# A change to a kernel

A Trainium2 kernel in raw Bass. Each change is traced through the code before it is run; then its result is given, and at the end why.

## The inputs

The reference program's inputs, by name, type and shape:

~~~text
x: float32 [2048, 512]
adj: float32 [2048, 2048]
L0_gnn_adj_scaling_factor: float32 []
L0_gnn_weight: float32 [512, 512]
L0_gnn_wgt_alpha: float32 []
L0_gnn_act_alpha: float32 []
L0_gnn_act_alpha2: float32 []
L1_gnn_W1: float32 [512, 64]
L1_gnn_W2: float32 [64, 64]
L1_gnn_W3: float32 [512, 64]
L1_gnn_U1_0: float32 [512, 512]
L1_gnn_U1_1: float32 [512, 512]
L1_gnn_U2_0: float32 [512, 512]
L1_gnn_U2_1: float32 [512, 512]
L1_gnn_gamma: float32 [512]
L1_gnn_beta: float32 [512]
~~~

## The kernel

This version passes the check below. Parts that the changes do not touch are left out, as marked.

~~~python
import numpy as np
import concourse.bass as bass
from concourse import mybir
from contextlib import ExitStack
F32, F16, I32 = mybir.dt.float32, mybir.dt.float16, mybir.dt.int32
ALU, ACT, AX = mybir.AluOpType, mybir.ActivationFunctionType, mybir.AxisListType
P = 128
N, D, DA = 2048, 512, 64
T = N // P
KC = D // P
G = 4
NG = T // G
CH = 512
NC = N // CH
ROUND = 12582912.0
# ... lines 16 to 43 left out
R_FIRST = 9
R_LATE = 4
R_BEHIND = ((0, 1, 1, 1), (1, 3, 4, 3))
# ... lines 47 to 50 left out
def diffusion(s, g):
    first = R_FIRST + sum(R_BEHIND[s][:g]) + s * (T - R_LATE)
    return [divmod(first + j, T) for j in range(R_BEHIND[s][g])]
# ... lines 54 to 61 left out
class Chain:
    def __init__(self, eng, sem, base=0):
        self.eng, self.sem, self.base, self.n = eng, sem, base, 0
    def __call__(self, ins, behind=0):
        self.n += 1
        ins.then_inc(self.sem, 1)
        self.eng.wait_ge(self.sem, self.base + self.n - behind)
    def free(self, ins):
        self.n += 1
        ins.then_inc(self.sem, 1)
def build(nc, x, adjT, scal, w, W1T, W2, W3, U10, U11, U20, U21, gamma, beta, out):
    ctx = ExitStack()
    with ctx:
# ... lines 75 to 92 left out
        E = sb("E", [P, 2 * G, N], F32)
# ... lines 94 to 97 left out
        AT, ET = turns[:, 0, :, :, :], turns[:, 1, :, :, :]
# ... lines 99 to 121 left out
        sc = sb("sc", [P, 32], F32)
# ... lines 123 to 156 left out
        wq = E[:, 7, 0:N // 2].bitcast(F16).rearrange("p (k d) -> p k d", k=KC)
# ... lines 158 to 160 left out
        w_raw = ET[:, :, :, :].rearrange("p h t c -> p (h t c)").bitcast(F32).rearrange("p (k d) -> p k d", k=KC)
# ... lines 162 to 167 left out
        (s_const, s_ident, s_scal, s_win, s_uin, s_wsmall, s_gb, s_vmean, s_wstat, s_wvar, s_lnvar, s_quantw, s_wscale,
         s_uscaled, s_upart_h, s_upart_l, s_lnpow, s_xq, s_xqT, s_xqTc, s_mm1, s_mm1r, s_sup, s_w12, s_wpk) = [sem(n) for n in (
            "s_const", "s_ident", "s_scal", "s_win", "s_uin", "s_wsmall", "s_gb", "s_vmean", "s_wstat", "s_wvar", "s_lnvar",
            "s_quantw", "s_wscale", "s_uscaled", "s_upart_h", "s_upart_l", "s_lnpow", "s_xq", "s_xqT", "s_xqTc",
            "s_mm1", "s_mm1r", "s_sup", "s_w12", "s_wpk")]
# ... lines 173 to 195 left out
        c_dve, c_act = sem("c_dve"), sem("c_act")
# ... lines 197 to 230 left out
        def _(sp):
            sp.dma_start(w_raw, weights_src(w)).then_inc(s_win, 16)
            sp.dma_start(sc[:, 0:4], scal.partition_broadcast(P)).then_inc(s_scal, 16)
# ... lines 234 to 333 left out
            def r_span(rs, a, b):
# ... lines 335 to 337 left out
                else:
                    with sp.Fori(a, b, 2) as t:
# ... lines 340 to 376 left out
            def pairs(s, g):
                last = s == 1 and g == NG - 1
                if last:
# ... lines 380 to 385 left out
                for i in range(G):
# ... lines 387 to 394 left out
                    if last and i == 1:
# ... lines 396 to 398 left out
                    if last and i == 2:
# ... lines 400 to 427 left out
        def _(pool):
# ... lines 429 to 438 left out
            for m, v in ((ident, 1.0), (id_sw, SW), (ident32, 1.0), (minus, -1.0), (minus_e, -1.0 / SE)):
                q.affine_select(out=m[:, :], in_=m[:, :], compare_op=ALU.not_equal, fill=v, base=0,
# ... lines 441 to 447 left out
            q.tensor_tensor(sc[:, 11:12], sc[:, 10:11], powc[:, 0, 0:1], ALU.pow).then_inc(s_wscale, 1)
# ... lines 449 to 457 left out
            def u_lo(n):
                pool.wait_ge(s_upart_h, n + 1)
                q.tensor_tensor(u_parts[n][:, :, 1, :], u_raw, u_parts[n][:, :, 0, :],
                                ALU.subtract).then_inc(s_upart_l, 1)
# ... lines 462 to 466 left out
            def x_lo(n, halves):
                pool.wait_ge(s_xf, n + 1)
                pool.wait_ge(s_xh, n + 1)
                q.tensor_tensor(halves[:, 1, :], XF[:, :], halves[:, 0, :], ALU.subtract).then_inc(s_xl, 1)
            def pk_lo(n, s, t, before, count):
# ... lines 472 to 474 left out
                q.tensor_tensor(Plz[0:DA, i], PKf[0:DA, :], Phh[0:DA, i], ALU.subtract).then_inc(s_pklo, 1)
                pool.wait_ge(s_pklo, 2 * n + 1 + OPEN)
                q.tensor_tensor(Khl[DA:P, s, i], PKf[DA:P, :], Khl[DA:P, s, i], ALU.subtract).then_inc(s_pklo, 1)
                pool.wait_ge(s_pklo, 2 * n + 2 + OPEN)
            def v_lo(m, halves=VHL):
                pool.wait_ge(s_vh, m + 1)
                q.tensor_tensor(halves[:, 1, :], RT[:, :], halves[:, 0, :], ALU.subtract).then_inc(s_vl, 1)
            def of(halves, t):
                return halves[:, bass.ds(t, 1), :, :].rearrange("p o h d -> p (o h) d")
            def l0(t):
                pool.wait_ge(s_var, t + 1)
                q.tensor_tensor(sc[:, 14:15], sc[:, 13:14], powc[:, 0, 0:1], ALU.pow).then_inc(s_pow, 1)
# ... lines 487 to 496 left out
            with pool.Fori(2, T) as t:
# ... lines 498 to 509 left out
            def r_span(rs, a, b):
                with pool.Fori(a, b) as t:
                    r_sum(rs, t, a >= T - R_LATE)
            def post(t, last=False):
                if last:
# ... lines 515 to 517 left out
                q.tensor_tensor(XHL[:, 1, :], WF[:, :], XHL[:, 0, :], ALU.subtract).then_inc(s_wl, 1)
                if not last:
# ... lines 520 to 545 left out
        def _(pe):
            mm, tr = nc.tensor.matmul, nc.tensor.transpose
            pe.wait_ge(s_ident, 10)
            pe.wait_ge(s_const, 4)
            pe.wait_ge(s_vmean, 1)
            mm(LB[0][:, 0:2], mean_w[:, :], sc[:, 5:7], start=True, stop=True).then_inc(s_wstat, 1)
            pe.wait_ge(s_wsmall, 48)
            for k in range(KC):
                i = mm(LB[1][:, k * DA:(k + 1) * DA], w1t[:, k * P:(k + 1) * P], w2s, start=True, stop=True)
            i.then_inc(s_w12, 1)
            pe.wait_ge(s_quantw, 1)
            banks = (AB, RB)
            def xq_transposed(b, i):
                t = b * G + i
                pe.wait_ge(s_xq, b + 1)
                pe.wait_ge(s_xqTc, max(t - 1, 0) + OPEN)
                for k in range(KC):
                    ins = tr(TB[i % 2][:, :].bitcast(F16)[:, k * P:(k + 1) * P], xq[b % 2][:, i, k * P:(k + 1) * P], ident[:, :])
                ins.then_inc(s_xqT, 1)
            def xq_product(b, i):
                t = b * G + i
                pe.wait_ge(s_xqTc, t + 1 + OPEN)
                pe.wait_ge(s_mm1r, max(t - 1, 0) + OPEN)
                for k in range(KC):
                    ins = mm(banks[i % 2][:, :], XT[:, i % 2, k, :], wq[:, k, :], start=(k == 0), stop=(k == KC - 1))
                ins.then_inc(s_mm1, 1)
            for b in range(NG):
                xq_transposed(b, 0)
                for i in range(1, G):
                    xq_transposed(b, i)
                    xq_product(b, i - 1)
                xq_product(b, G - 1)
            def adj_product_hi(t, h):
                pe.wait_ge(s_ah, t + 1)
                pe.wait_ge(s_x1, t)
                for j in range(T):
                    mm(AB[:, :], turns[:, h, 0, j, :], sup[:, j, :], start=(j == 0), stop=False)
            def adj_product_lo(t, h, n=None):
                pe.wait_ge(s_al, t + 1)
                for j in range(T):
                    if j == T // 4 and n is not None:
                        x_halves_turned(n)
                    mm(AB[:, :], turns[:, h, 1, j, :], sup[:, j, :], start=False, stop=(j == T - 1))
                pe.wait_ge(s_part, t + 1)
                mm(LB[0][:, 0:1], key_sums[:, h, :], powc[:, 1, 0:1], start=True, stop=True).then_inc(s_mm2, 1)
            def three(dst, hi, lo, whi, wlo, first=True, last=True):
                n = 0
                for a, b in ((hi, whi), (lo, whi), (hi, wlo)):
                    for k in range(KC):
                        i = mm(dst, a(k), b(k), start=(first and n == 0), stop=(last and n == 3 * KC - 1))
                        n += 1
                return i
            xh, xl = (lambda k: XT[:, 0, k, :]), (lambda k: XT[:, 1, k, :])
            def turned(bank, src):
                for k in range(KC):
                    i = mm(bank[:, k * P:(k + 1) * P], src(k), ident32[:, :], is_transpose=True,
                           start=(k == 0), stop=(k == KC - 1), skip_group_check=True)
                return i
            def less(bank, hi, unit):
                return mm(bank[:, :], unit[:, :], hi, start=False, stop=True, skip_group_check=True)
            def x_halves_turned(n):
                pe.wait_ge(s_pkc, n + OPEN)
                pe.wait_ge(s_xh, n + 1)
                pe.wait_ge(s_xl, n + 1 + OPEN)
                for h in range(2):
                    for k in range(KC):
                        c = h * KC + k
                        i = tr(XB[:, :].bitcast(F16)[:, c * P:(c + 1) * P],
                               XR[:, bass.ds(n, 1), h, k * P:(k + 1) * P].rearrange("p o d -> p (o d)"), ident[:, :])
                i.then_inc(s_xT, 1)
            def x_turned(n):
                pe.wait_ge(s_pkc, T + OPEN)
                pe.wait_ge(s_wf, n - T + OPEN)
                pe.wait_ge(s_xf, n + 1)
                turned(XB, lambda k: XF[:, k * P:(k + 1) * P]).then_inc(s_xT, 1)
            def x_rest(n):
                pe.wait_ge(s_xTh, n - T + 1)
                less(XB, XT[:, 0, :, :].rearrange("p k c -> p (k c)"), minus).then_inc(s_xTs, 1)
            def pk_product(n, bank):
                three(bank[:, 0:P], lambda k: WPK[:, k, 0, :], lambda k: WPK[:, k, 1, :], xh, xl).then_inc(s_pk, 1)
            def post0(n):
                pe.wait_ge(s_xTc, n + 1)
                pe.wait_ge(s_ue, n + OPEN)
# ... lines 629 to 634 stand in the diff
                pk_product(n, XB)
                pe.wait_ge(s_ue, n + OPEN)
                three(UB[:, :], xh, xl, lambda k: U10p[:, k, 0, :], lambda k: U10p[:, k, 1, :]).then_inc(s_u, 1)
                pe.wait_ge(s_ve, n + OPEN)
                three(RB[:, :], xh, xl, lambda k: U11p[:, k, 0, :], lambda k: U11p[:, k, 1, :]).then_inc(s_v, 1)
            pe.wait_ge(s_sup, NG)
            adj_product_hi(0, 0)
# ... lines 642 to 648 stand in the diff
                post0(t - 1)
            with pe.Fori(1, T - 1, 2) as odd:
                layer0(odd, 1)
                layer0(odd + 1, 0)
            layer0(T - 1, 1)
            x_halves_turned(T - 1)
            post0_last(T - 1)
            def logits_chunk(s, gq, t, c):
                m = NC * (t + s * T) + c
                if gq or isinstance(t, int):
                    pe.wait_ge(s_lc, m - 1 + OPEN)
                elif c >= 2:
                    pe.wait_ge(s_lc, NC * t + c - 1 + OPEN)
                else:
                    pe.wait_ge(s_lc, NC * t + OPEN)
                keys = Khl[:, s, c * CH:(c + 1) * CH]
                mm(LB[c % 2][:, :], Phh[:, bass.ts(t, P)], keys, start=True, stop=False)
                mm(LB[c % 2][:, :], Plz[:, bass.ts(t, P)], keys, start=False, stop=True).then_inc(s_lf, 1)
            def logits(s, g):
                pe.wait_ge(s_pklo, 2 * T * (s + 1) + OPEN)
                if s + g == 0:
                    pe.wait_ge(s_x1, T)
                if g == 0:
                    r = s * (T - R_LATE)
                    if s:
                        pe.wait_ge(s_xf, 2 * T)
                    for t in range(G):
                        for c in range(NC):
                            logits_chunk(s, s * NG, t, c)
                            n = 2 * (NC * t + c)
                            if s == 0 and n == R_HI - 2:
                                pe.wait_ge(s_vl, T + OPEN)
                            r_products(0, r, r % 2, (AB, RB)[r % 2], n, n + 2)
                    return
                with pe.Fori(g * G, g * G + G) as t:
                    for c in range(NC):
                        logits_chunk(s, s * NG + g, t, c)
            def r_products(rs, t, odd, bank, a, b):
                r = t + rs * T
                vs = XR if rs else VR
                if rs and isinstance(t, int) and t == 0 and a == 0:
                    pe.wait_ge(s_vr, 16)
                    pe.wait_ge(s_vl, 2 * T - 1 + OPEN)
                for k in range(a, b):
                    if rs and isinstance(t, int) and t == 0 and k == R_HI - 2:
                        pe.wait_ge(s_vl, 2 * T + OPEN)
                    if k == 0:
                        pe.wait_ge(s_atinh[odd], 8 * r - 8 * odd + 16)
                    if k == R_HI:
                        pe.wait_ge(s_atinl, 16 * r + 16)
                    j = k // 2 if k < R_HI else k - R_HI
                    if k < R_HI:
                        i = mm(bank[:, :], at_hi[odd][:, j, :], vs[:, j, k % 2, :], start=(k == 0), stop=False)
                    else:
                        i = mm(bank[:, :], AT[:, 1, j, :], vs[:, j, 0, :], start=False, stop=(k == R_ALL - 1))
                    if k == R_HI - 1:
                        i.then_inc(s_rh, 1)
                    if k == R_ALL - 1:
                        i.then_inc(s_r, 1)
            def bank_free(s, c):
                kind, t = BANK_USES[s][c - 2]
                if kind == "r":
                    pe.wait_ge(s_re, t + 1 + OPEN)
                elif s == 0:
                    pe.wait_ge(s_xf, t + T + 1)
                else:
                    pe.wait_ge(s_ue, t + 2 * T + 1 + OPEN)
            def r_one(rs, t):
                woven = rs == 0 and t in (0, T - R_LATE)
                if not woven:
                    pe.wait_ge(s_re, t - 1 + rs * T + OPEN)
                r_products(rs, t, t % 2, (AB, RB)[t % 2], R_HI if woven else 0, R_ALL)
            def r_span(rs, a, b):
                with pe.Fori(a, b, 2) as t:
                    if a != T - R_LATE + 1:
                        pe.wait_ge(s_re, t - 1 + rs * T + OPEN)
                    r_products(rs, t, 1, RB, 0, R_ALL)
                    pe.wait_ge(s_re, t + rs * T + OPEN)
                    r_products(rs, t + 1, 0, AB, 0, R_ALL)
            def e_turned(qq, slot, c):
# ... lines 729 to 747 left out
            def u_product(t):
# ... lines 749 to 754 left out
                three(UB[:, :], xh, xl, lambda k: UW[:, k, 0, :], lambda k: UW[:, k, 1, :], first=False).then_inc(s_u, 1)
# ... lines 756 to 850 left out
        def _(act):
# ... lines 852 to 862 left out
            def support_out(t):
                act.wait_ge(s_mm1, t + 1 + OPEN)
                a(to_round[:, t, :], (AB, RB)[t % 2][:, :], ACT.Copy, scale=sc[:, 22:23]).then_inc(s_mm1r, 1)
            def support_rounded(b):
                tiles = slice(G * b, G * b + G)
                act.wait_ge(s_lifted, b + 1)
                a(sup[:, tiles, :], to_round[:, tiles, :], ACT.Copy, bias=-ROUND).then_inc(s_sup, 1)
# ... lines 870 to 911 left out
            def post0(t, last=False):
                if last:
# ... lines 914 to 917 left out
                if not last:
# ... lines 919 to 924 left out
                if not last:
# ... lines 926 to 937 left out
            with act.Fori(2, T - 1) as t:
# ... lines 939 to 998 left out
            def r_span(rs, a, b):
                late = a >= T - R_LATE
                with act.Fori(a, b, 2) as t:
# ... lines 1002 to 1049 left out
                e_lo(qq, 2)
                e_hi(qq, 3)
                if post:
                    xT_hi(t - 1 + T)
                if ahead:
                    act.wait_ge(s_tf, NC * (qq + 1) + OPEN)
                    logits_out(qq + 2 * G, slot, (0, 1))
                e_lo(qq, 3)
                if more:
                    e_hi(qq + 1, 0)
                if post:
                    xT_lo(t - 1 + T)
                    post_out(t - 1)
                if more:
                    e_lo(qq + 1, 0)
                    e_hi(qq + 1, 1)
                if post:
                    w_out(t - 1)
                if ahead:
                    logits_out(qq + 2 * G, slot, (2, 3))
                    if s:
                        squared(qq + 2 * G, slot)
                a_out(s, g, t, slot, bank_of(s, g, R_BEHIND[s][g] + i))
                if more:
                    e_lo(qq + 1, 1)
                    e_hi(qq + 1, 2)
                if post:
                    pk(t - 1 + T, 1, t - 1, UB)
            def group_start(s, g):
                t, rows = G * g, diffusion(s, g)
                if s == 0 and g:
                    xT_hi(t - 1 + T)
                    xT_lo(t - 1 + T)
                    post_out(t - 1)
                    w_out(t - 1)
                    if g < NG - 1:
                        terms(s, g + 1, range(early(g + 1)))
                    pk(t - 1 + T, 1, t - 1, UB)
                for j, (rs, r) in enumerate(rows):
                    r_out(rs, r, bank_of(s, g, j), half=(j < len(rows) - 1))
                    if s and j == 0 and 0 < g < NG - 1:
                        terms(s, g + 1, range(early(g + 1)))
                e_hi(t + s * T, 0)
                e_hi(t + s * T, 1)
            def pairs(s, g):
                for i in range(G):
                    tile(s, g, i)
            def last_post():
                xT_hi(2 * T - 1)
                xT_lo(2 * T - 1)
                pk(2 * T - 1, 1, T - 1, UB)
                w_out(T - 1)
                post_out(T - 1)
            step_order(0, logits, terms, r_one, r_span, group_start, pairs, last_post)
            step_order(1, logits, terms, r_one, r_span, group_start, pairs, last_post)
        @block.vector
        def _(dve):
            v = nc.vector
            ch = Chain(dve, c_dve)
            dve.wait_ge(s_win, 16)
            for k in range(KC):
                i = v.bn_stats(st6[:, k, :], w_raw[:, k, :])
            ch(i)
            ch(v.bn_aggr(sc[:, 16:18], st6[:, :, :].rearrange("p a b -> p (a b)")))
            ch(v.tensor_tensor(sc[:, 6:7], sc[:, 16:17], sc[:, 16:17], ALU.mult))
            ch(v.tensor_tensor(sc[:, 6:7], sc[:, 6:7], sc[:, 17:18], ALU.add))
            dve.wait_ge(s_scal, 16)
            v.tensor_copy(sc[:, 5:6], sc[:, 16:17]).then_inc(s_vmean, 1)
            dve.wait_ge(s_wstat, 1)
            NW = D * D
            ch(v.tensor_copy(sc[:, 7:9], LB[0][:, 0:2]))
            ch(v.tensor_tensor(sc[:, 9:10], sc[:, 7:8], sc[:, 7:8], ALU.mult))
            ch(v.tensor_tensor(sc[:, 9:10], sc[:, 8:9], sc[:, 9:10], ALU.subtract))
            v.tensor_scalar(sc[:, 10:11], sc[:, 9:10], NW / (NW - 1.0), None, ALU.mult).then_inc(s_wvar, 1)
            ch(v.reciprocal(sc[:, 18:22], sc[:, 0:4]))
            ch(v.tensor_scalar(sc[:, 22:23], sc[:, 2:3], 1.0 / 15, None, ALU.mult))
            ch(v.tensor_scalar(sc[:, 23:24], sc[:, 1:2], 1.0 / 7, None, ALU.mult))
            ch(v.tensor_scalar(sc[:, 24:25], sc[:, 3:4], 1.0 / (15 * SA), sc[:, 0:1], ALU.mult, ALU.mult))
            ch(v.tensor_tensor(sc[:, 24:25], sc[:, 24:25], sc[:, 18:19], ALU.mult))
            dve.wait_ge(s_wscale, 1)
# ... lines 1130 to 1137 stand in the diff
                    (ch if i == G - 1 else ch.free)(v.bn_stats(st6[:, i, :], x_all[:, G * b + i, :]))
                for i in range(G):
                    (ch if i == G - 1 else ch.free)(v.bn_aggr(mv[:, G * b + i, :], st6[:, i, :]))
                tiles = slice(G * b, G * b + G)
                v.tensor_scalar(rstd[:, tiles], mv[:, tiles, 1], EPS, None, ALU.add).then_inc(s_lnvar, 1)
            ch.free(v.memset(pre[:, :, :, :], 0.0))
            ch.free(v.memset(ge[:, :, :], 0.0))
            ch(v.memset(flag[:, :], 0.0))
            def quantise_x(b):
                tiles = slice(G * b, G * b + G)
                dve.wait_ge(s_lnpow, b + 1)
                for i in range(G):
                    t = G * b + i
                    (ch if i == G - 1 else ch.free)(v.tensor_scalar(
                        to_round[:, t, :], x_all[:, t, :], mv[:, t, 0:1], rstd[:, t:t + 1], ALU.subtract, ALU.mult))
                u = to_round[:, tiles, :]
                ch(v.tensor_scalar(u, u, 0.0, sc[:, 20:21], ALU.max, ALU.mult))
                ch(v.tensor_scalar(u, u, 1.0, 15.0, ALU.min, ALU.mult))
                if b >= 2:
                    dve.wait_ge(s_xqT, G * (b - 1) + OPEN)
                else:
                    dve.wait_ge(s_quantw, 1)
                v.tensor_scalar(xq[b % 2], u, ROUND, ROUND, ALU.add, ALU.subtract).then_inc(s_xq, 1)
            def quantise_support(b):
                tiles = slice(G * b, G * b + G)
                dve.wait_ge(s_mm1r, G * (b + 1) + OPEN)
                u = to_round[:, tiles, :]
                ch(v.tensor_scalar(u, u, sc[:, 23:24], 0.0, ALU.mult, ALU.max))
                ch(v.tensor_scalar(u, u, sc[:, 21:22], 15.0, ALU.mult, ALU.mult))
                if b < NG - 1:
                    v.tensor_scalar(u, u, 15.0, ROUND, ALU.min, ALU.add).then_inc(s_lifted, 1)
                else:
                    ch(v.tensor_scalar(u, u, 15.0, ROUND, ALU.min, ALU.add))
                    v.tensor_scalar(sup[:, tiles, :], u, ROUND, None, ALU.subtract).then_inc(s_sup, 1)
            def wpk_parts(ct):
                dve.wait_ge(s_w12, 1)
                ct(v.tensor_scalar(AD[:, 0:KC * DA], LB[1][:, 0:KC * DA], SW, None, ALU.mult))
                ct(v.tensor_scalar(AD[:, KC * DA:2 * KC * DA], w3s.rearrange("p k d -> p (k d)"), SW, None, ALU.mult))
                for wi in range(2):
                    src = AD[:, wi * KC * DA:(wi + 1) * KC * DA].rearrange("p (k c) -> p k c", k=KC)
                    c = slice(wi * DA, (wi + 1) * DA)
                    v.tensor_copy(WPK[:, :, 0, c], src).then_inc(s_wpk, 1)
                    dve.wait_ge(s_wpk, 2 * wi + 1)
                    v.tensor_tensor(WPK[:, :, 1, c], src, WPK[:, :, 0, c], ALU.subtract).then_inc(s_wpk, 1)
            def adj_sums(t):
                dve.wait_ge(s_raw, 16 * t + 16)
                v.tensor_reduce(key_sums[:, t % 2, :], raw[:, t % 2, :].rearrange("p (j c) -> p c j", j=T), AX.X,
                                ALU.add).then_inc(s_part, 1)
            def adj_lo(t):
                dve.wait_ge(s_ah, t + 1)
                v.scalar_tensor_tensor(turns[:, t % 2, 1, :, :].rearrange("p t c -> p (t c)"), raw[:, t % 2, :], SA,
                                       turns[:, t % 2, 0, :, :].rearrange("p t c -> p (t c)"), ALU.mult,
# ... lines 1190 to 1204 stand in the diff
                dve.wait_ge(s_diag, t)
                ct(v.tensor_tensor(own, raw[:, t % 2, bass.ts(t, P)], ident32[:, :], ALU.add))
                dve.wait_ge(s_diagout, 16 * t)
# ... lines 1208 to 1218 stand in the diff
                ct(v.tensor_scalar(sc[:, 25:26], LB[0][:, 0:1], 2.0, 1.0, ALU.mult, ALU.add))
                ct(v.tensor_scalar(sc[:, 25:26], sc[:, 25:26], 1e-12, SA, ALU.max, ALU.mult))
                v.scalar_tensor_tensor(X1T, AB[:, :], sc[:, 24:25], x_all[:, t, :], ALU.mult, ALU.add).then_inc(s_x1, 1)
                dve.wait_ge(s_x1, t + 1)
                ct(v.bn_stats(st6[:, 0, :], X1T))
                ct.free(v.reciprocal(rinv[:, bass.ds(t, 1)], sc[:, 25:26]))
                ct(v.bn_aggr(mv[:, 0, :], st6[:, 0, :]))
                v.tensor_scalar(sc[:, 13:14], mv[:, 0, 1:2], EPS, None, ALU.add).then_inc(s_var, 1)
                dve.wait_ge(s_pow, t + 1)
# ... lines 1228 to 1237 stand in the diff
            layer0(T - 1, True)
            base -= 3
            base += per0 * T
            def row(k):
                return g4[:, k, :]
            def pair(k):
                return g4[:, k:k + 2, :]
            junk = [WS[:, :].bitcast(mybir.dt.bfloat16)[:, h * N:(h + 1) * N] for h in range(2)]
            def s_of(e, t, k, op):
                return v.scalar_tensor_tensor(junk[t % 2], e, g4[:, k, t:t + 1], e, op, ALU.mult,
                                              accum_out=g4[:, F_, t:t + 1])
            def both(k):
                return g4[:, k:k + 1, :].broadcast_to([P, 2, G])
            def bisect(e, t):
                c = slice(t, t + 1)
                lo, hi, u, f, tgt, a1, a2 = (g4[:, k, c] for k in (LO, HI, U, F_, TGT, A1, A2))
                v.memset(lo, E_LOW)
                v.memset(hi, E_TOP)
                v.drain()
                with dve.Fori(0, BISECT):
                    v.tensor_tensor(u, lo, hi, ALU.add)
                    v.drain()
                    v.tensor_scalar(u, u, 0.5, None, ALU.mult)
                    v.drain()
                    s_of(e, t, U, ALU.is_ge)
                    v.drain()
                    v.tensor_tensor(a1, f, tgt, ALU.is_ge)
                    v.drain()
                    v.tensor_tensor(a2, a1, u, ALU.mult)
                    v.scalar_tensor_tensor(u, a1, 2 * E_TOP, u, ALU.mult, ALU.add)
                    v.drain()
                    v.tensor_tensor(lo, lo, a2, ALU.max)
                    v.tensor_tensor(hi, hi, u, ALU.min)
                    v.drain()
                v.tensor_copy(g4[:, THR, c], lo)
                v.drain()
            def rank_equals(e, t):
                thr, rest, a2 = g4[:, THR, t:t + 1], g4[:, A1, t:t + 1], g4[:, A2, t:t + 1]
                s_of(e, t, THR, ALU.is_gt)
                v.reciprocal(a2, thr)
                v.drain()
                v.tensor_tensor(rest, g4[:, TGT, t:t + 1], g4[:, F_, t:t + 1], ALU.subtract)
                v.drain()
                v.tensor_tensor(rest, rest, a2, ALU.mult)
                v.drain()
                v.tensor_scalar(rest, rest, 1.0, None, ALU.add)
                c16 = WS[:, :].bitcast(F16)
                cnt = [c16[:, 0:N], c16[:, N:2 * N]]
                v.tensor_scalar(cnt[0], e, thr, None, ALU.is_equal)
                v.drain()
                def running(bufs, k, size):
                    sh = 1
                    while sh < size:
                        a, b = bufs[k], bufs[1 - k]
                        v.tensor_tensor(b[:, :, sh:], a[:, :, sh:], a[:, :, :size - sh], ALU.add)
                        v.tensor_copy(b[:, :, :sh], a[:, :, :sh])
                        v.drain()
                        k, sh = 1 - k, 2 * sh
                    return k
                k = running([u.rearrange("p (b r) -> p b r", r=RUN) for u in cnt], 0, RUN)
                runs = cnt[k].rearrange("p (b r) -> p b r", r=RUN)
                free = [cnt[1 - k][:, h * (N // RUN):(h + 1) * (N // RUN)].unsqueeze(1) for h in range(2)]
                v.tensor_copy(free[0], runs[:, :, RUN - 1].unsqueeze(1))
                v.drain()
                before = free[running(free, 0, N // RUN)][:, 0, :N // RUN - 1]
                v.tensor_tensor(runs[:, 1:, :], runs[:, 1:, :], before.unsqueeze(2).broadcast_to([P, N // RUN - 1, RUN]),
                                ALU.add)
                v.drain()
                v.tensor_scalar(cnt[k], cnt[k], rest, None, ALU.is_ge)
                v.drain()
                v.scalar_tensor_tensor(cnt[k], e, thr, cnt[k], ALU.is_equal, ALU.mult)
                v.drain()
                v.scalar_tensor_tensor(e, cnt[k], 1.0, e, ALU.is_lt, ALU.mult)
                v.drain()
            def slots_of(g):
                first = (g % 2) * G
                return [(first + t, t) for t in range(G)], bass.ds(first, G)
            def largest(g, gq, ct, part):
                for slot, t in slots_of(g)[0][part]:
                    dve.wait_ge(s_lc, NC * G * gq + NC * (t + 1) + OPEN)
# ... lines 1318 to 1327 left out
            def first_guess(g, gq, ct):
                tiles, sl = slots_of(g)
                def moments():
# ... lines 1331 to 1338 left out
                    ct(v.scalar_tensor_tensor(row(VAR), row(MSQ), 1.0 / N, row(A1), ALU.mult, ALU.subtract))
# ... lines 1340 to 1352 left out
            def search(g, gq, ct):
# ... lines 1354 to 1356 left out
                if s == 0:
# ... lines 1358 to 1361 left out
                    ct.free(v.tensor_tensor(row(LNU), row(LNU), row(MEAN), ALU.subtract))
# ... lines 1363 to 1366 left out
                for it in range(SEARCH_N):
# ... lines 1368 to 1379 left out
                    ct(v.tensor_tensor(row(D_), row(F_), row(TGT), ALU.subtract))
                    ct.free(v.copy_predicated(pair(HI), gi2[:, 0:2, :], pair(U)))
                    ct(v.copy_predicated(pair(LO), gi2[:, 2:4, :], pair(U)))
                    if it == 0:
# ... lines 1384 to 1389 left out
                        ct(v.scalar_tensor_tensor(row(A1), row(A1), 0.0, row(A2), ALU.min, ALU.subtract))
                        ct(v.scalar_tensor_tensor(row(A1), row(A1), -1.0, row(U), ALU.mult, ALU.mult))
                        ct(v.tensor_tensor(row(U), row(A1), row(B0), ALU.min))
                    elif it < SEARCH_N - 1:
                        ct(v.tensor_tensor(g4[:, DU:WD + 1, :], g4[:, U:DHI + 1, :], g4[:, UP:DLO + 1, :], ALU.subtract))
# ... lines 1395 to 1399 left out
                        ct(v.tensor_tensor(pair(S0), g4[:, U:LO + 1:LO - U, :], pair(S0), ALU.subtract))
# ... lines 1401 to 1419 left out
            def settle(g, gq, ct):
# ... lines 1421 to 1432 left out
                for slot, t in tiles:
                    ct(v.tensor_scalar(WS[:, :], E[:, slot, :], g4[:, HI, t:t + 1], None, ALU.subtract))
# ... lines 1435 to 1448 left out
                ct.free(v.tensor_tensor(h8[:, :, :], pre[:, 0, :, 9:], many(THR), ALU.subtract))
# ... lines 1450 to 1507 left out
            start = base
            for s in range(2):
                SEARCH_N = SEARCH[s]
                for g in range(NG):
                    ct = Chain(dve, c_dve, start)
# ... lines 1513 to 1529 left out
            ch = Chain(dve, c_dve, start)
            dve.wait_ge(s_gb, 32)
            for b, (t0, t1) in enumerate(FIN):
# ... lines 1533 to 1537 left out
                ch.free(v.tensor_tensor(x1, x1, wide(bet), ALU.add))
# ... lines 1539 to 1544 left out
                for t in range(k):
                    ch(v.bn_stats(st6[:, t, :], y[:, t, :]))
                for t in range(k):
                    ch(v.bn_aggr(mv[:, t0 + t, :], st6[:, t, :]))
                v.tensor_scalar(frs[:, t0:t1], mv[:, t0:t1, 1], EPS * SV * SV, None, ALU.add).then_inc(s_fvar, 1)
                dve.wait_ge(s_frs, b + 1)
                for t in range(k):
                    m = t0 + t
                    ch.free(v.tensor_scalar(y[:, t, :], y[:, t, :], mv[:, m, 0:1], frs[:, m:m + 1],
                                            ALU.subtract, ALU.mult))
                dve.wait_ge(c_dve, ch.base + ch.n)
                ch(v.tensor_tensor(y, y, wide(gam), ALU.mult))
# ... lines 1557 to 1578 left out
~~~

## The check

Each version is built for the chip and then run in the instruction-level simulator with its race detector on. The run must end, and the outputs must be finite and agree with the reference within bounds. A version can fail by a data race, a semaphore race, a deadlock, NaN or inf, wrong values, a read of memory that it has not written, or a refusal by the build. The simulator fills memory that was never written with NaN and refuses most reads of bytes that still belong to an earlier tile.

## Change 1, to the kernel above

~~~diff
--- before.py
+++ after.py
@@ -629,6 +629,7 @@
                 three(UB[:, :], xh, xl, lambda k: U10p[:, k, 0, :], lambda k: U10p[:, k, 1, :]).then_inc(s_u, 1)
                 pe.wait_ge(s_ve, n + OPEN)
                 three(RB[:, :], xh, xl, lambda k: U11p[:, k, 0, :], lambda k: U11p[:, k, 1, :]).then_inc(s_v, 1)
+                pe.wait_ge(s_wpk, 4)
                 pk_product(n, XB)
             def post0_last(n):
                 pe.wait_ge(s_xTc, n + 1)
@@ -642,7 +643,6 @@
             adj_product_lo(0, 0)
             pe.wait_ge(s_upart_h, 2)
             pe.wait_ge(s_upart_l, 2)
-            pe.wait_ge(s_wpk, 4)
             def layer0(t, h):
                 adj_product_hi(t, h)
                 adj_product_lo(t, h, t - 1)
@@ -1130,8 +1130,7 @@
             ch(v.tensor_scalar(w_raw, w_raw, sc[:, 7:8], sc[:, 11:12], ALU.subtract, ALU.mult))
             ch(v.tensor_scalar(w_raw, w_raw, sc[:, 19:20], 1.0, ALU.mult, ALU.min))
             ch(v.tensor_scalar(w_raw, w_raw, -1.0, 7.0, ALU.max, ALU.mult))
-            ch(v.tensor_scalar(w_raw, w_raw, ROUND, ROUND, ALU.add, ALU.subtract))
-            v.tensor_copy(wq, w_raw).then_inc(s_quantw, 1)
+            v.tensor_scalar(wq, w_raw, ROUND, ROUND, ALU.add, ALU.subtract).then_inc(s_quantw, 1)
             for b in range(NG):
                 dve.wait_ge(s_xin[b], 16)
                 for i in range(G):
@@ -1190,15 +1189,14 @@
                                        ALU.subtract).then_inc(s_al, 1)
             quantise_x(0)
             quantise_x(1)
-            adj_sums(0)
+            quantise_x(2)
             quantise_support(0)
-            quantise_x(2)
+            quantise_x(3)
             quantise_support(1)
-            quantise_x(3)
             quantise_support(2)
-            wpk_parts(ch)
             quantise_support(3)
             adj_lo(0)
+            adj_sums(0)
             base = ch.n
             per0 = 9
             def own_block(t, ct):
@@ -1208,11 +1206,12 @@
                 ct(v.tensor_scalar(diag[:, t % 2, 0, :], own, SA, None, ALU.mult))
                 v.scalar_tensor_tensor(diag[:, t % 2, 1, :], own, SA, diag[:, t % 2, 0, :], ALU.mult,
                                        ALU.subtract).then_inc(s_diag, 1)
-            def layer0(t, last=False):
+            def layer0(t, last=False, first=False):
                 ct = Chain(dve, c_dve, t * per0 + base)
                 if not last:
                     adj_sums(t + 1)
                     adj_lo(t + 1)
+                if not last and not first:
                     own_block(t + 1, ct)
                 dve.wait_ge(s_mm2, t + 1)
                 dve.wait_ge(s_x1out, 16 * t + OPEN)
@@ -1228,10 +1227,17 @@
                 dve.wait_ge(s_xl, t + OPEN)
                 ct(v.tensor_scalar(tmp, X1T, mv[:, 0, 0:1], sc[:, 14:15], ALU.subtract, ALU.mult))
                 v.tensor_scalar(XF[:, :], tmp, 0.0, SX, ALU.max, ALU.mult).then_inc(s_xf, 1)
-                assert ct.n == per0 - (3 if last else 1)
-            own_block(0, ch)
+                assert ct.n == per0 - (3 if last or first else 1)
             base = ch.n
-            with dve.Fori(0, T - 1) as t:
+            layer0(0, first=True)
+            ct = Chain(dve, c_dve, base + per0 - 3)
+            own_block(0, ct)
+            own_block(1, ct)
+            wpk_parts(ct)
+            base += ct.n - 3
+            v.tensor_copy(sc[:, 26:27], sc[:, 25:26]).then_inc(c_dve, 1)
+            dve.wait_ge(c_dve, base + per0)
+            with dve.Fori(1, T - 1) as t:
                 layer0(t)
                 v.tensor_copy(sc[:, 26:27], sc[:, 25:26]).then_inc(c_dve, 1)
             dve.wait_ge(c_dve, base + per0 * (T - 1))
~~~

### Trace

**1. The hunks, in order.**
- PE `post0`: `pe.wait_ge(s_wpk, 4)` now stands before `pk_product(n, XB)`. Touches WPK and XB.
- PE, before `layer0`: the same wait is removed.
- DVE weights: the in-place rounding and the `tensor_copy` become one `tensor_scalar` from `w_raw` to `wq`, which increments s_quantw. One `ch` fewer.
- DVE start: new order x0, x1, x2, s0, x3, s1, s2, s3, `adj_lo(0)`, `adj_sums(0)`. `wpk_parts` leaves this place. Touches xq, to_round, key_sums, s_part, s_al.
- DVE `layer0`: gains `first`, which skips `own_block`. The assert is widened.
- DVE loop: trip 0 is peeled, followed by `own_block(0)`, `own_block(1)`, `wpk_parts(ct)`, a base correction, a copy and a wait. The Fori starts at 1. Touches c_dve, own, diag, AD, WPK.

**2. Can PE read WPK before it is written?**
The printed readers of WPK on PE are the `pk_product` calls. The first is in `post0(0)`, inside PE `layer0(1, 1)`. It now follows `pe.wait_ge(s_wpk, 4)`, and `wpk_parts` makes 2 increments for each of 2 `wi`, so 4 means all parts are done. `post0_last` runs after earlier `post0` calls on the same in-order queue. Ordered.

Does the later wait form a cycle? DVE reaches `wpk_parts` after `layer0(0)`, which needs s_mm2 at 1. PE gives that in `adj_product_lo(0, 0)`, before any s_wpk wait. `own_block(1)` needs s_diagout at 16. The SP lines for it are left out. Nothing printed closes a cycle.

**3. Is the fused rounding legal and equal?**
`v.tensor_scalar(wq, w_raw, ROUND, ROUND, ALU.add, ALU.subtract)` has fp32 in and fp16 out, both in SBUF. The Trainium skill's VectorE page gives fp32 internal compute, so the rounding happens before the cast. `quantise_x` writes `xq` in the same form. The source was completed by the preceding `ch`, and s_quantw still marks the last printed read of `w_raw`, so a later overwrite of ET keeps its signal. Nothing wrong here.

**4. Does the new quantise order deadlock?**
- `quantise_x(2)` needs s_xqT at 4, transposes of tiles 0 to 3. These need s_xqTc up to 2 and small values of s_mm1r.
- `quantise_x(3)` needs s_xqT at 8, hence s_xqTc at 6. `quantise_support(0)` has already given s_lifted 1.
- ACT's `support_rounded(1)` needs s_lifted 2, which needs s_mm1r at 8. It must therefore stand after `support_out(7)` and cannot block tiles 0 to 5.

The buffers `xq[0]` and `xq[1]` are rewritten only after batches 0 and 1 are transposed. Within the printed lines there is no cycle. ACT's exact order is left out.

**5. `adj_sums(0)` after `adj_lo(0)`.**
PE waits s_al at 1, then s_part at 1, before it reads `key_sums`. Both come from DVE without needing PE in between. Closed by `pe.wait_ge(s_part, t + 1)`.

**6. Moved scratch.**
`wpk_parts` writes `AD[:, 0:512]` and reads LB[1] and w3s after `layer0(0)` instead of before. The definitions of AD, w3s, X1T and tmp are left out, so aliasing cannot be decided. On PE, LB[1] is next written in `logits_chunk`, behind s_pklo. This stays open and carries no weight.

**7. Does the c_dve arithmetic agree?**
Let B be `ch.n` at the second `base = ch.n`. `ch` has base 0 and counts every increment, so c_dve is B once all have completed.

Counted increments in `layer0` without `own_block`: two on `sc[:, 25:26]`, `bn_stats`, `reciprocal` (free), `bn_aggr`, `tmp`. That is 6. The assert for `first` asks for 9 - 3 = 6, which agrees. After the peeled trip c_dve is B + 6.

`ct = Chain(dve, c_dve, base + per0 - 3)` starts at B + 6, correct.
- `own_block(0)`: own and diag hi, 2. The final `scalar_tensor_tensor` increments s_diag only. The normal trip's 8 = 6 + 2 confirms it.
- `own_block(1)`: 2.
- `wpk_parts(ct)`: two AD writes, 2. The four others go to s_wpk.

So `ct.n` is 6 and c_dve is B + 12. The copy to `sc[:, 26:27]` brings it to B + 13.

`base += ct.n - 3` gives B + 3. The wait `dve.wait_ge(c_dve, base + per0)` asks for B + 12, although the count after the copy is B + 13. It is already met before the copy completes.

**8. Could that be resolved elsewhere, for example in the loop's base?**
In trip t the chain's base is `t * per0 + base`. At t = 1 that is 9 + B + 3 = B + 12, while the true count is B + 13. Each trip adds 8 + 1 = 9, so the lag of one stays: at t = 8 the chain expects B + 75 and the true count is B + 76; at t = 14, B + 129 against B + 130. The wait after the loop asks for B + 3 + 135 = B + 138 against B + 139. Then `base -= 3` and `base += per0 * T` carry the lag into the later chains. In the old code the start was exact: after 15 trips, base + 135. The new assert checks only `ct.n` and cannot see the base.

**9. What does a lag of one do?**
Trip t = 1, `own_block(2)`. `ct(v.tensor_tensor(own, raw..., ident32, ALU.add))` increments to B + 14 on completion, but its wait asks for B + 12 + 1 = B + 13. The copy before the loop already supplies that. The next wait, `dve.wait_ge(s_diagout, 32)`, concerns the DMA of block 0 and says nothing of this write. Then `v.tensor_scalar(diag[:, 0, 0, :], own, SA, ...)` reads `own`, with the write to `own` not known complete.

Does the engine's order cover it? The VectorE page says that the DRAIN does not make a same-engine read after write safe without a semaphore. Here the semaphore wait is met by the preceding instruction's increment, so it orders nothing.

The same holds for `sc[:, 25:26]`, written and then read by the next instruction, and for `st6` before `bn_aggr`. No `v.drain()` stands in this loop.

**10. Which class?**
All c_dve increments shown come from DVE in order, and the wait is simply one too low, so two engines are not competing for it. No wait is too high, so there is no hang. The unordered accesses are to SBUF bytes of `own`, on every schedule.

**11. Weighing.**
The queue reorder, the fused rounding and the s_wpk move hold on the printed lines. The aliasing of AD remains unseen. The base correction is short by one: it should account for `ct.n - 2` extra increments and adds `ct.n - 3`. The forecast is that the race detector first reports an unordered write and read on DVE in the first Fori trip, at `own` in `own_block(2)`. Wrong values would only be a later consequence.

Verdict before the run: it fails with a data race (chance of passing: 4 in 100).

### Result

The version failed with a data race.

~~~text
RaceCondition: Single-core race (core 0)
READ(E) without proper synchronization with prior op WRITE(E) which is DVE instruction #130, but this READ is only synchronized with DVE instructions through #127.
Prior Instruction I-10359 : DVE TensorTensor out=[dt.float32@E_set+13568:[[16384, 128], [1, 128]]] in=[dt.float32@E_set:R[DVE_tmp_10366][[16384, 128], [1, 128]], dt.float32@ident32_set:[[128, 128], [1, 128]]] op=AluOpType.add  update:S[c_dve]++1
Current Instruction I-10380 : DVE TensorScalarPtr out=[dt.float16@diag_set:R[DVE_tmp_10378][[512, 128], [1, 128]]] in=[dt.float32@E_set+13568:[[16384, 128], [1, 128]], 1024] op0=AluOpType.mult reverse0=False op1=AluOpType.bypass reverse1=False apply_transpose=False is_tensor_scalar_addr=False is_scalar_tensor_tensor=False is_tensor_tensor_scan=False negate_second_output=False  update:S[c_dve]++1
~~~

## Trying a fix

Steps 7 to 9 found this: the write of `own`, DVE #130, is synchronized only through #127, the copy to `sc[:, 26:27]` before `adj_sums(2)` and `adj_lo(2)`. The one lagging line is `base += ct.n - 3`; correcting it repairs every later wait.

~~~diff
--- before.py
+++ after.py
@@ -1235,5 +1235,5 @@
             own_block(1, ct)
             wpk_parts(ct)
-            base += ct.n - 3
+            base += ct.n - 2
             v.tensor_copy(sc[:, 26:27], sc[:, 25:26]).then_inc(c_dve, 1)
             dve.wait_ge(c_dve, base + per0)
~~~

With `ct.n` at 6 the base becomes B + 4, so the wait after the copy asks for B + 13, the true count, and trip 1 starts there. After 14 trips of 9 both stand at B + 139, so no wait is too high. What could remain is a hidden fault: raw, diag or AD reuse now that `own_block` and `wpk_parts` run later, resting on left-out lines. That risk is moderate. Chance of passing: 85 in 100.

The patched version passed the check.

The run confirms that `base += ct.n - 2` is enough for this check; the patched version was not run on a chip. The patch cures the fault: each `c_dve` wait whose base had lagged by one now counts the increment that it was written to count, and no order beyond the intended one is added. It gives up no part of the change. The moved hunks passed only together, so none is proven alone. The assert on `ct.n` still cannot see a wrong base.

## Why change 1 failed

The rule is that queue order alone does not make a read after a write safe between back-to-back Vector operations; where a semaphore wait is to order them, its count must not be met before the producer completes. It comes from the Trainium skill's VectorE page, which reports measured stale tails on trn2, so a chip could read stale `own` columns. Before the change, `base` was taken straight from `ch.n` after `own_block(0, ch)`, and each loop trip added exactly `per0`.

The trace in hindsight. Steps 7 to 9 decided it, and their `c_dve` numbers hold on a recount. The pass of the patched version supports steps 2 to 5 within the simulator: the moved s_wpk wait, the fused rounding, the new quantise order and the later `adj_sums(0)` raise no fault there. Step 6 left the aliasing of AD open because its definition is left out; the patched version keeps that move, and the check found nothing. Step 4 inferred part of ACT's order, because the lines that set it are left out. The further unordered pairs in step 9, at `sc[:, 25:26]` and `st6`, share the same base and go with it.

To carry over. When a loop trip is peeled and extra chained instructions are placed before the loop, recount the semaphore's true value at loop entry, including the manual increment, and compare it with the first trip's `Chain` base. An assert on `ct.n` does not test that base.
